# A change to a kernel

A Trainium2 kernel in raw Bass. Each change is traced through the code before it is run; then its result is given, and at the end why.

## The inputs

The reference program's inputs, by name, type and shape:

~~~text
L0_attn_a_hidden_states: float32 [2, 1024, 128]
L0_attn_a_Wq: float32 [128, 256]
L0_attn_a_Wk: float32 [128, 256]
L0_attn_a_Wv: float32 [128, 1024]
L0_attn_a_Wo: float32 [1024, 128]
L0_attn_b_rkv_w: float32 [768, 128]
L0_attn_b_out_w: float32 [128, 256]
L0_attn_b_time_decay: float32 [128]
L0_attn_b_time_first: float32 [128]
L0_attn_b_time_decay_rev: float32 [128]
L0_attn_b_time_first_rev: float32 [128]
L0_ffn_wqkv: float32 [2, 128, 1536]
L0_ffn_q_scale: float32 [2, 64]
L0_ffn_k_scale: float32 [2, 64]
L0_ffn_wo: float32 [2, 512, 128]
L0_ffn_ln_g: float32 [2, 128]
L0_ffn_ln_b: float32 [2, 128]
L0_ffn_w1: float32 [2, 128, 682]
L0_ffn_b1: float32 [2, 682]
L0_ffn_w2: float32 [2, 341, 128]
L0_ffn_b2: float32 [2, 128]
~~~

## The kernel

This version passes the check below. Parts that the changes do not touch are left out, as marked.

~~~python
import math
from contextlib import ExitStack
import numpy as np
import concourse.bass as bass
from concourse import mybir
B, N, D = 2, 1024, 128
P = 128
NT = N // P
TOK = B * N
CH = 512
NCH = TOK // CH
LN_EPS = 1e-5
AH, AF, AV = 16, 16, 64
HG = 4
# ... lines 15 to 19 left out
HID = int(D * 4 * 2 / 3)
HC = [(c * P, min(P, HID - c * P)) for c in range(-(-HID // P))]
NG = DEPTH * NT
# ... lines 23 to 35 left out
def shape_constants():
    ident = np.eye(P, dtype=np.float32)
    mean = np.full((P, P), 1.0 / D, np.float32)
# ... lines 39 to 68 left out
def build(nc, t_in, out):
    nc.disable_value_cache = True
    ctx = ExitStack()
    with ctx:
        def sem(name):
            return ctx.enter_context(nc.semaphore(name))
        def at_least(eng, s, value):
            if isinstance(value, int) and value <= 0:
                return
            eng.wait_ge(s, value)
# ... lines 79 to 83 left out
        y0 = sb("y0", [P, B, 1 + N])
# ... lines 85 to 89 left out
        ln_sqr = sb("ln_sqr", [P, 2, CH])
        ln_inv = sb("ln_inv", [P, 2, CH])
        wqkv = sb("wqkv", [P, DEPTH, 3 * INNER])
        mask = sb("mask", [P, NT, P], BF16)
        rot = sb("rot", [P, DEPTH, 4, NT, DH])
        gains = sb("gains", [P, 2, DEPTH, DH])
        dram = nc.dram_tensor("parts_dram", [2, 3, AH * AF, TOK], BF16, kind="Internal").ap()
        ld_x, ld_const = sem("ld_x"), sem("ld_const")
        ld_tab, ld_qkv, tab_done = sem("ld_tab"), sem("ld_qkv"), sem("tab_done")
        set_up, x_turned, x_in = sem("set_up"), sem("x_turned"), sem("x_in")
        ln_added, ln_centred, ln_squared = sem("ln_added"), sem("ln_centred"), sem("ln_squared")
        ln_var, ln_logged, ln_scaled, ln_done = (sem("ln_var"), sem("ln_logged"), sem("ln_scaled"),
                                                 sem("ln_done"))
        st = sem("stored")
        def y0_chunk(c):
            b, h = divmod(c * CH, N)
            return y0[:, b, 1 + h:1 + h + CH]
        def x_chunk(c):
            b, h = divmod(c * CH, N)
            return xT[:, b, h:h + CH]
        def ln_tensor(pe, n):
            base = NCH * n
            def variance(c):
                pe.wait_ge(ln_squared, base + c + 1)
                pe.matmul(ps[c][:, :], mean, ln_sqr[:, c % 2, :], start=True, stop=True).then_inc(ln_var, 1)
            for c in range(NCH):
                x_ready[n](pe, c)
                pe.matmul(ps[4 + c][:, :], centre, x_chunk(c), start=True, stop=True).then_inc(ln_centred, 1)
                if c >= 1:
                    variance(c - 1)
            variance(NCH - 1)
        def ln_scalar(act, n):
            base = NCH * n
            act.preload_act_table_set(EXP_SET)
            def inverse(c):
                act.wait_ge(ln_var, base + c + 1)
                if c >= 2:
                    act.wait_ge(ln_done, base + c - 1)
                act.activation(ln_inv[:, c % 2, :], ps[c][:, :], ACT.Ln, bias=eps_col[:, 0:1])\
                    .then_inc(ln_logged, 1)
                act.wait_ge(ln_logged, base + c + 1)
                act.activation(ln_inv[:, c % 2, :], ln_inv[:, c % 2, :], ACT.Exp, scale=-0.5)\
                    .then_inc(ln_scaled, 1)
            for c in range(NCH):
                act.wait_ge(ln_centred, base + c + 1)
                if c >= 2:
                    act.wait_ge(ln_var, base + c - 1)
                act.activation(ln_sqr[:, c % 2, :], ps[4 + c][:, :], ACT.Square).then_inc(ln_squared, 1)
                if c >= 1:
                    inverse(c - 1)
            inverse(NCH - 1)
        def ln_vector(dve, n):
            if n == 2:
                add_stream(dve)
            for c in range(NCH):
                dve.wait_ge(ln_scaled, NCH * n + c + 1)
                dve.tensor_tensor(y0_chunk(c), ps[4 + c][:, :], ln_inv[:, c % 2, :], ALU.mult)\
                    .then_inc(ln_done, 1)
            dve.wait_ge(ln_done, NCH * (n + 1))
        def normalise(n, eng):
            {nc.tensor: ln_tensor, nc.scalar: ln_scalar, nc.vector: ln_vector}[eng](eng, n)
        def add_stream(dve):
            for c in range(NCH):
                dve.tensor_tensor(x_chunk(c), x_chunk(c), y0_chunk(c), ALU.add).then_inc(ln_added, 1)
        y_done = sem("y_done")
        a_x = sem("a_x")
        r_x = sem("r_x")
        x_ready = [lambda e, c: e.wait_ge(x_in, c + 1),
                   lambda e, c: e.wait_ge(a_x, 2 * B * NHG),
                   lambda e, c: e.wait_ge(ln_added, c + 1),
                   lambda e, c: e.wait_ge(r_x, c + 1)]
        def load_first(sp):
            for c in range(NCH):
                sp.dma_start(x_tok[:, 4 * c:4 * c + 4, :],
                             t_in["x"].rearrange("b (t p) d -> p (b t) d", p=P)[:, 4 * c:4 * c + 4, :])\
                    .then_inc(ld_x, 16)
                if c == 0:
                    sp.dma_start(square[:, :, :], t_in["square"]).then_inc(ld_const, 16)
                    sp.dma_start(identB[:, :], t_in["identB"]).then_inc(ld_const, 16)
                    sp.dma_start(cols[:, :], t_in["cols"]).then_inc(ld_const, 16)
        def load_tables(sp):
            sp.dma_start(rot[:, 0], t_in["rot"]).then_inc(ld_tab, 16)
            sp.dma_start(rot[:, 1], t_in["rot"]).then_inc(ld_tab, 16)
            sp.dma_start(mask[:, :, :], t_in["mask"]).then_inc(ld_tab, 16)
            for l in range(DEPTH):
                for k, name in enumerate(("q_scale", "k_scale")):
                    sp.dma_start(gains[:, k, l, :], t_in[name][l:l + 1, :].to_broadcast([P, DH]))\
                        .then_inc(ld_tab, 16)
            sp.dma_start(wqkv[:, :, :], t_in["wqkv"].rearrange("l p n -> p l n")).then_inc(ld_qkv, 16)
        def set_constants(pool):
            pool.memset(eps_col[:, 0:1], LN_EPS).then_inc(set_up, 1)
            pool.memset(eps_col[:, 1:2], 0.5 * math.log(SS_SHIFT)).then_inc(set_up, 1)
            pool.memset(eps_col[:, 2:3], 1.0).then_inc(set_up, 1)
            pool.memset(y0[:, :, 0:1], 0.0).then_inc(set_up, 1)
        def scale_tables(pool):
            pool.wait_ge(ld_tab, 16 * (3 + 2 * DEPTH))
            HF = DH // 2
            for l in range(DEPTH):
                for k in range(2):
                    for i, lo, hi, g0 in ((k, 0, DH, 0), (2 + k, 0, HF, HF), (2 + k, HF, DH, 0)):
                        t_ = rot[:, l, i, :, lo:hi]
                        pool.tensor_tensor(t_, t_, gains[:, k, l, g0:g0 + hi - lo].unsqueeze(1)
                                           .to_broadcast([P, NT, hi - lo]), ALU.mult).then_inc(tab_done, 1)
        def turn_input(pe):
            pe.wait_ge(ld_const, 48)
            pe.wait_ge(ld_x, 16 * NCH)
            for c in range(NCH):
                for k in range(4):
                    last = pe.transpose(ps[c][:, k * P:(k + 1) * P], x_tok[:, 4 * c + k, :], ident)
                last.then_inc(x_turned, 1)
        def copy_input(act):
            act.wait_ge(set_up, 4)
            for c in range(NCH):
                act.wait_ge(x_turned, c + 1)
                act.copy(x_chunk(c), ps[c][:, :]).then_inc(x_in, 1)
        with ExitStack() as s0:
            x_tok = sb("x_tok", [P, TOK // P, D], stack=s0)
        start = dict(load_first=load_first, load_tables=load_tables, set_constants=set_constants,
                     scale_tables=scale_tables, turn_input=turn_input, copy_input=copy_input)
        linear_attention(nc, t_in, sb, sem, bank, ps, dram, xT, y0, ident, causal, weight, eps_col,
                         a_x, at_least, y0_chunk, ln_done, lambda eng: normalise(0, eng), start)
        F = ffn_sems(sem)
        def run_ffn(call, n):
            ffn(nc, t_in, sb, ps, F, call, y0, y_done, ident, centre, mean, identB, eps_col, cols, at_least,
                wqkv, mask, rot, ld_tab, ld_qkv, tab_done,
                lambda eng: normalise(n, eng))
        run_ffn(0, 1)
        rwkv(nc, t_in, sb, sem, bank, ps, xT, y0, cols, r_x,
             lambda eng: normalise(2, eng), lambda eng, c: eng.wait_ge(ln_done, 2 * NCH + c + 1))
        run_ffn(1, 3)
        store_out(nc, sb, sem, ps, out, xT, ident, st, add_stream,
                  lambda e, c: e.wait_ge(ln_added, NCH + c + 1))
def store_out(nc, sb, sem, ps, out, xT, ident, st, add_stream, x_ready):
    turned, copied = sem("out_turned"), sem("out_copied")
    with ExitStack() as stack:
        o_tok = sb("o_tok", [P, TOK // P, D], stack=stack)
        with nc.Block() as block:
            @block.tensor
            def _(pe):
                for c in range(NCH):
# ... lines 230 to 235 left out
            def _(act):
                for c in range(0, NCH, 2):
# ... lines 238 to 241 left out
            def _(dve):
                add_stream(dve)
                for c in range(1, NCH, 2):
# ... lines 245 to 247 left out
            def _(sp):
                for c in range(NCH):
# ... lines 250 to 252 left out
                sp.wait_ge(st, 16 * NCH)
def linear_attention(nc, t_in, sb, sem, bank, ps, parts, xT, y0, ident, causal, weight, eps_col,
                     a_x, at_least, y0_chunk, ln_done, normalise, start):
    NV = AV + 1
# ... lines 257 to 259 left out
    PAIR, HALF = 2, P // 2
# ... lines 261 to 286 left out
    with ExitStack() as stack:
# ... lines 288 to 304 left out
        def project_tokens(pe, b, v, at):
            t, r = divmod(v, 3)
            moving = wqk[:, :, :].rearrange("p a n -> p (a n)") if r == 0 else wv[:, (r - 1) * CH:r * CH]
            pe.matmul(at, y0[:, b, 1 + t * P:1 + (t + 1) * P], moving, start=True, stop=True).then_inc(tok_proj, 1)
        def take_tokens(eng, b, v, at):
            t, r = divmod(v, 3)
            eng.wait_ge(tok_proj, UNITS_B * b + v + 1)
            done = tok_by_act if eng is nc.scalar else tok_by_dve
            if r == 0:
                dst = x_ext[:, t].rearrange("p a h f -> p (a h) f")[:, :, 1:XF]
                src = at.rearrange("p (h f) -> p h f", f=AF)
                if eng is nc.scalar:
                    eng.activation(dst, src, ACT.Copy, scale=0.5).then_inc(done, 1)
                else:
                    eng.tensor_scalar(dst, src, 0.5, None, ALU.mult).then_inc(done, 1)
            else:
                copy = eng.copy if eng is nc.scalar else eng.tensor_copy
                copy(values[:, t, 8 * (r - 1):8 * r, 0:AV], at.rearrange("p (h e) -> p h e", h=8)).then_inc(done, 1)
        def tokens_taken(eng, b, v):
            n = b * UNITS_B + v
            eng.wait_ge((tok_by_act, tok_by_dve)[n % 2], n // 2 + 1)
# ... lines 326 to 329 left out
        def features(eng, main, rest_, x, done):
            lead = [list(d) for d in x.ap][:-1]
            for out, (lo, hi) in zip((main, rest_), PARTS_OF):
                own = x[:, :, lo:hi].unsqueeze(3).to_broadcast([P, HG, hi - lo, REACH])
                reach = bass.AP(tensor=x.tensor, offset=x.offset + lo, ap=[*lead, [1, hi - lo], [1, REACH]])
                out = out[:, :, 0:(hi - lo) * REACH].rearrange("p h (i d) -> p h i d", d=REACH)
                last = eng.tensor_tensor(out, own, reach, ALU.mult)
            last.then_inc(done, 1)
        with ExitStack() as early:
            part = sb("part", [P, 4, 3, 2, CH], BF16, early)
            rest = sb("rest", [P, 2, CH], F32, early)
            NQK = 4 * NCH
            with nc.Block() as block:
# ... lines 343 to 364 left out
                def _(pool):
                    start["set_constants"](pool)
                    pool.memset(values[:, :, :, AV:NV], 1.0).then_inc(ones_in, 1)
                    for at in (0, XF):
                        pool.memset(x_ext[:, :, :, :, at:at + 1], 1.0).then_inc(ones_in, 1)
# ... lines 370 to 372 left out
                def _(pe):
                    start["turn_input"](pe)
                    normalise(pe)
                    pe.wait_ge(ld_w, 48)
                    pe.wait_ge(ln_done, NCH)
# ... lines 378 to 381 left out
                    for u in range(NQK):
                        c, g = divmod(u, 4)
                        at_least(pe, r1_done, u - 3)
# ... lines 385 to 390 left out
                def _(act):
# ... lines 392 to 395 left out
                    normalise(act)
# ... lines 397 to 409 left out
                def _(dve):
# ... lines 411 to 414 left out
                    normalise(dve)
                    for u in range(NQK):
                        dve.wait_ge(p1_done, u + 1)
                        at_least(dve, p3_done, u - 1)
# ... lines 419 to 427 left out
        wo = s("a_wo", [P, AH * AV // P, D])
# ... lines 429 to 447 left out
        with nc.Block() as block:
# ... lines 449 to 457 left out
            def _(pool):
                def key_features(n):
                    s_, j, hg = place(n)
                    if j == NT - 1:
                        return
                    b = s_ // NHG
                    pool.wait_ge(x_wrapped, b * NT + j + 1)
                    made = keys_with(n) - 1
                    at_least(pool, updated, made - 1)
# ... lines 467 to 479 left out
            def _(pe):
                def scores(n):
                    s_, j, hg = place(n)
                    if j == 0:
                        pe.wait_ge(stacked[s_ % 2], (s_ // 2 + 1) * (16 * 2 * len(PAIRS)))
                    at_least(pe, squared, n - 1)
                    for h in range(HG):
                        last = pe.matmul(score_bank[n % 2][:, h * P:(h + 1) * P],
                                         k_stack[0:KROWS, s_ % 2, h, j * P:(j + 1) * P],
                                         q_stack[0:KROWS, s_ % 2, h, j * P:(j + 1) * P],
                                         start=True, stop=True, skip_group_check=True)
                    last.then_inc(scored, 1)
                def own_tile(n):
                    s_, j, hg = place(n)
                    pe.wait_ge(masked, n + 1)
                    at_least(pe, y_out, n)
# ... lines 496 to 502 left out
                def earlier_tiles(n):
                    s_, j, hg = place(n)
# ... lines 505 to 523 left out
                def update(n):
                    s_, j, hg = place(n)
# ... lines 526 to 529 left out
                    at_least(pe, state_out, made)
# ... lines 531 to 535 left out
                    for h in range(HG):
                        at = (HG + h % PAIR) * NV
                        last = pe.matmul(state_bank[REST * h:REST * (h + 1), at:at + NV],
# ... lines 539 to 541 left out
                def turn_features(n):
# ... lines 543 to 546 left out
                    at_least(pe, f_main_out, i - 1)
# ... lines 548 to 550 left out
                    at_least(pe, f_rest_out, i - 1)
                    at_least(pe, y_copied, n - 2)
                    pe.transpose(rest_at, rest_q[:, i % 2].rearrange("p h f -> p (h f)"), ident).then_inc(f_rest_turned, 1)
                def turn_y(n):
# ... lines 555 to 557 left out
                    at_least(pe, y_copied, n)
# ... lines 559 to 561 left out
                def output(g, c):
                    if g < 0:
                        return
                    s_, half = divmod(g, 2)
                    if c == 0:
                        pe.wait_ge(ld_wo, 16)
                        pe.wait_ge(y_copied, s_ * NT + (half + 1) * (NT // 2))
                        at_least(pe, a_x, g)
                    last = pe.matmul(out_bank, wo[:, 2 * (s_ % NHG) + c, :],
# ... lines 571 to 577 left out
                for n in range(ALL):
                    s_, j, hg = place(n)
# ... lines 580 to 586 left out
                    if j in (5, 6):
                        output(2 * s_, j - 5)
                    if j in (1, 2):
                        output(2 * s_ - 1, j - 1)
                    if n == ALL // B - 1:
                        pe.wait_ge(y_out, n + 1)
                        pe.wait_ge(f_main_out, queries_with(n))
                        pe.wait_ge(a_x, 2 * s_ + 1)
# ... lines 595 to 604 left out
            def _(act):
                def take_state(n):
                    s_, j, hg = place(n)
# ... lines 608 to 620 left out
                def take_rest(n):
# ... lines 622 to 625 left out
                    at_least(act, y_turned, n - 1)
                    act.activation(f_rest[:, i % 2], rest_at, ACT.Copy, scale=weight[:, 1:2]).then_inc(f_rest_out, 1)
                def square(n):
# ... lines 629 to 631 left out
                    at_least(act, masked, n - 1)
                    act.activation(sq[:, n % 2], score_bank[n % 2].rearrange("p (h n) -> p h n", h=HG),
                                   ACT.Square, bias=eps_col[:, 2:3], scale=0.25).then_inc(squared, 1)
                def copy_y(n):
                    if n < 0:
                        return
                    s_, j, hg = place(n)
                    act.wait_ge(y_turned, n + 1)
                    at_least(act, heads_out, 2 * (s_ - 1) + j // (NT // 2) + 1)
# ... lines 641 to 655 left out
            def _(dve):
                def mask_own(n):
# ... lines 658 to 660 left out
                    at_least(dve, y_summed, n - 1)
# ... lines 662 to 664 left out
                def query_features(n):
                    if n >= ALL or n % NT == 0:
                        return
                    s_, j, hg = place(n)
                    i = queries_with(n)
                    dve.wait_ge(x_wrapped, s_ // NHG * NT + j + 1)
                    at_least(dve, f_rest_turned, i - 2)
                    x = x_ext[:, j, 0, hg * HG:(hg + 1) * HG, :]
                    features(dve, feat_q[:, i % 2], rest_q[:, i % 2], x, fq_in)
                def normalise_tile(n):
# ... lines 675 to 681 left out
                    at_least(dve, y_turned, n - 1)
# ... lines 683 to 685 left out
                def add_heads(g):
                    s_, half = divmod(g, 2)
                    dve.wait_ge(heads_out, g + 1)
                    dst = xT[:, s_ // NHG, half * CH:(half + 1) * CH]
# ... lines 690 to 693 left out
                for n in range(ALL):
                    s_, j, hg = place(n)
# ... lines 696 to 699 left out
                    if j == 7:
                        add_heads(2 * s_)
                    if j == 3 and s_:
                        add_heads(2 * s_ - 1)
# ... lines 704 to 709 left out
def ffn_sems(sem):
    names = """ld_wo ld_w1 ld_w2 set_up h_in qk_done qkv_done qk_squared v_out v_mixed_0 v_mixed_1 ss_in ss_clipped ss_log
        qk_inv qk_rotated qk_summed qk_normed qk_turned q_out k_out sim_done max_done exp_done sum_inv p_normed
# ... lines 713 to 715 left out
def ffn(nc, t_in, sb, ps, S, call, y0, y_done, ident, centre, mean, identB, eps_col, cols, at_least,
        wqkv, mask, rot, ld_tab, ld_qkv, tab_done, normalise):
    G0 = call * NG
    with ExitStack() as stack:
# ... lines 720 to 722 left out
        wo = s("wo", [P, INNER // P, D])
        w1 = s("w1", [P, 2 * HID])
        w2 = s("w2", [P, len(HC), D])
# ... lines 726 to 730 left out
        rot_b = s("rot_b", [P, B, 2 * INNER])
        v_nat = s("v_nat", [P, 2, B, INNER])
        v_mix = s("v_mix", [P, 2, B, INNER])
        qT = s("qT", [P, 2, B, HEADS // 2, P])
        kT = s("kT", [P, 2, B, HEADS // 2, P])
        neg_max = s("neg_max", [P, B, 2, HEADS // 2])
        prob = s("prob", [P, B, HEADS, P])
        p_sum = s("p_sum", [P, B, HEADS])
        p_inv = s("p_inv", [P, B, HEADS])
        probT = s("probT", [P, B, HEADS, P])
        oT = s("oT", [P, 2, HEADS // 2, B, P])
        h2 = s("h2", [P, B, P])
        c_sq = s("c_sq", [P, B * P])
        v_log = s("v_log", [P, B * P])
        v_inv = s("v_inv", [P, B * P])
        normed = s("normed", [P, B * P])
        hn = s("hn", [P, B * P])
        gel = s("gel", [P, len(HC), B * P])
        hid = s("hid", [P, len(HC), B * P])
        BP = B * P
        wqkv_flat = wqkv.rearrange("p l n -> p (l n)")
        rot_flat = rot.rearrange("p l i t d -> p (l i t d)")
        qk_bank = ps[0:2]
        v_bank = ps[2]
        sim_bank = ps[3:5]
        turn_bank = ps[5:7]
        m_bank = ps[7]
        hid_bank = [ps[2], *turn_bank]
        HORDER = (1, 2, 0)
        def slots(eng, stage):
            stage(0, 0, True, False, False, False)
            stage(1, 1, True, True, False, False)
            stage(2, 0, True, True, True, False)
            stage(3, 1, True, True, True, True)
            with eng.Fori(2, NG // 2) as pair:
                stage(eng.snap(pair * 2), 0, True, True, True, True)
                stage(eng.snap(pair * 2 + 1), 1, True, True, True, True)
            stage(NG, 0, False, True, True, True)
            stage(NG + 1, 1, False, False, True, True)
            stage(NG + 2, 0, False, False, False, True)
        def run(on, *calls):
            if on:
                for f, *args in calls:
                    f(*args)
        def known(eng, value):
            return value if isinstance(value, int) else eng.snap(value)
        def cap(value, most):
            return min(value, most) if isinstance(value, int) else value
        def w(eng, name, value):
            total = G0 * PER[name] + value
            at_least(eng, S[name], total)
        PER = dict(h_in=2, qk_done=4, qkv_done=2, qk_squared=4, v_out=2, v_mixed_0=16, v_mixed_1=16, ss_in=2, ss_clipped=2, ss_log=2,
                   qk_inv=2, qk_rotated=2, qk_summed=2, qk_normed=2, qk_turned=4, q_out=2, k_out=2, sim_done=4,
                   max_done=4, exp_done=4, sum_inv=2, p_normed=2, p_turned=4, p_out_lo=2, p_out_hi=2, pv_done=2,
                   o_out_0=1, o_out_1=1, wo_done=1, mid_done=1, h2_in=2, centred=1, squared=1, var_done=1,
                   var_log=1, var_inv=1, normed=1, affine=1, hid_mm=3, gelu_done=3, hid_done=3, w2_done=1)
        def mixed(eng, g, par):
# ... lines 788 to 793 stand in the diff
                def load_wo(l):
                    sp.dma_start(wo[:, :, :], t_in["wo"][l].rearrange("(c p) n -> p c n", p=P))\
                        .then_inc(S["ld_wo"], 16)
                def load_w1(l):
                    sp.dma_start(w1[:, :], t_in["w1"][l]).then_inc(S["ld_w1"], 16)
                def load_w2(l):
                    full = HID // P
                    sp.dma_start(w2[:, 0:full, :], t_in["w2"][l, 0:full * P, :]
                                 .rearrange("(c p) n -> p c n", p=P)).then_inc(S["ld_w2"], 16)
                    sp.dma_start(w2[0:HC[-1][1], full, :], t_in["w2"][l, full * P:HID, :]).then_inc(S["ld_w2"], 16)
                load_wo(0)
                load_w1(0)
                load_w2(0)
                def stage(g, par):
                    w(sp, "v_out", 2 * g + 2)
                    w(sp, "pv_done", 2 * g - 2)
                    for rows, src in ((slice(0, WIN), par), (slice(WIN, P), 1 - par)):
                        sp.dma_start(v_mix[rows, par], v_nat[rows, src]).then_inc(S[f"v_mixed_{par}"], 16)
                last = NT + 2
                for g in range(4):
                    stage(g, g % 2)
                with sp.Fori(2, last // 2) as pair:
                    stage(sp.snap(pair * 2), 0)
                    stage(sp.snap(pair * 2 + 1), 1)
                w(sp, "wo_done", NT)
                sp.wait_ge(S["ld_wo"], 16 * (2 * call + 1))
                load_wo(1)
                w(sp, "hid_mm", 3 * NT)
                sp.wait_ge(S["ld_w1"], 16 * (2 * call + 1))
                load_w1(1)
                w(sp, "w2_done", NT)
                sp.wait_ge(S["ld_w2"], 32 * (2 * call + 1))
                load_w2(1)
                with sp.Fori(last // 2, NG // 2) as pair:
                    stage(sp.snap(pair * 2), 0)
                    stage(sp.snap(pair * 2 + 1), 1)
            @block.tensor
            def _(pe):
                def stage(g, par, on1, on2, on3, on4):
                    if on2:
                        g2, par2 = g - 1, 1 - par
                    if on3:
                        g3, par3 = g - 2, par
                    if on4:
                        g4 = g - 3
                    if on1:
                        layer1 = known(pe, g // NT * (3 * INNER))
                    def project(b, parts=(0, 1, 2)):
                        if b == 0:
                            w(pe, "h_in", 2 * g + 2)
                        if 0 in parts:
                            w(pe, "qk_rotated", 2 * g + b)
                        for k in parts:
                            bank = (*qk_bank, v_bank)[k]
                            if k == 2:
                                w(pe, "v_out", 2 * g + b)
                                if b == 0:
# ... lines 851 to 853 left out
                            last = pe.matmul(bank[:, :], h[:, par, b, :],
                                             wqkv_flat[:, bass.ds(layer1 + k * INNER, INNER)],
                                             start=True, stop=True)
                            last.then_inc(S["qkv_done" if k == 2 else "qk_done"], 1)
                    def similar(b):
# ... lines 859 to 863 left out
                        for half in range(2):
                            pe.matmul(sim_bank[half][:, :].rearrange("p (h n) -> p h n", h=4), identB[:, :],
                                      mask.rearrange("p t n -> p (t n)")[:, bass.ds(off, P)].unsqueeze(1)
# ... lines 867 to 881 left out
                    def turn_qk(b, m):
                        w(pe, "qk_normed", 2 * m + b + 1)
# ... lines 884 to 902 left out
                    def attend(b, m, slot):
# ... lines 904 to 907 left out
                        else:
                            w(pe, "o_out_0", m + 1)
                            if on4:
                                at_least(pe, y_done, G0 + g4 + 1)
# ... lines 912 to 931 left out
                    def take_mean_off():
                        w(pe, "h2_in", 2 * g3 + 2)
                        if on1:
# ... lines 935 to 968 left out
                    run(on1, (project, 0))
                    run(on4, *((hidden, c) for c in HORDER))
                    run(on2, (similar, 0))
                    run(on3, (turn_p, 1, g - 2))
                    run(on4, (down,))
                    run(on1, (project, 1))
                    run(on3, (attend, 1, g - 2, par))
                    run(on2, (turn_qk, 1, g - 1))
                    run(on3, (out_proj,))
                    run(on2, (similar, 1))
                    run(on3, (take_mean_off,))
                    run(on2, (turn_p, 0, g - 1))
                    run(on3, (variance,))
                    run(on1, (turn_qk, 0, g))
                    run(on2, (attend, 0, g - 1, 1 - par))
                normalise(pe)
# ... lines 985 to 989 left out
            def _(act):
                def stage(g, par, on1, on2, on3, on4):
                    if on2:
                        g2, par2 = g - 1, 1 - par
                    if on3:
                        g3, par3 = g - 2, par
                    if on4:
                        g4 = g - 3
                        cols_b1 = [known(act, g4 // NT * (2 * len(HC)) + (COL_B1 + len(HC) + c)) for c in HORDER]
# ... lines 999 to 1004 left out
                    def norms(b, g):
# ... lines 1006 to 1008 left out
                        w(act, "qk_normed", 2 * g + b - 1)
# ... lines 1010 to 1018 left out
                                last = act.activation(prob[:, b, hd, :], sim_bank[half][:, hh * P:(hh + 1) * P],
                                                      ACT.Exp, bias=neg_max[:, b, half, hh:hh + 1],
                                                      accum_out=p_sum[:, b, hd:hd + 1])
                            last.then_inc(S["exp_done"], 1)
                    def square_centred():
                        w(act, "centred", g3 + 1)
                        w(act, "var_done", g3)
                        act.activation(c_sq[:, :], v_bank[:, BP:2 * BP], ACT.Square).then_inc(S["squared"], 1)
                    def inverse_std():
                        w(act, "var_done", g3 + 1)
                        act.activation(v_log[:, :], v_bank[:, 0:BP], ACT.Ln, bias=eps_col[:, 0:1])\
                            .then_inc(S["var_log"], 1)
                        w(act, "var_log", g3 + 1)
                        w(act, "normed", g3)
                        act.activation(v_inv[:, :], v_log[:, :], ACT.Exp, scale=-0.5).then_inc(S["var_inv"], 1)
                    def copy_qk(b, m, slot):
                        w(act, "qk_turned", 4 * m + 2 * b + 1)
                        w(act, "sim_done", 4 * m - 6 + 2 * b)
                        act.copy(qT[:, slot, b, :, :], turn_bank[0][:, :].rearrange("p (c n) -> p c n", n=P))\
                            .then_inc(S["q_out"], 1)
                        w(act, "qk_turned", 4 * m + 2 * b + 2)
                        w(act, "sim_done", 4 * m - 2 + 2 * b)
                        act.copy(kT[:, slot, b, :, :], turn_bank[1][:, :].rearrange("p (c n) -> p c n", n=P))\
                            .then_inc(S["k_out"], 1)
                    def copy_p(b, m):
                        w(act, "p_turned", 4 * m + 2 * b + 1)
                        w(act, "pv_done", 2 * m + b - 1)
                        act.copy(probT[:, b, 0:4, :], turn_bank[0][:, :].rearrange("p (c n) -> p c n", n=P))\
                            .then_inc(S["p_out_lo"], 1)
                    def gelu(i):
                        c = HORDER[i]
                        w(act, "hid_mm", 3 * g4 + i + 1)
                        w(act, "hid_done", 3 * g4 - 2 + i)
                        m = HC[c][1]
                        act.activation(gel[0:m, i, :], hid_bank[c][0:m, BP:2 * BP], ACT.Gelu,
                                       bias=cols[0:m, bass.ds(cols_b1[i], 1)]).then_inc(S["gelu_done"], 1)
                    def copy_o():
                        w(act, "pv_done", 2 * g3 + 1)
                        w(act, "wo_done", g3 - 1)
                        act.copy(oT[:, par3, :, 0, :], m_bank[:, :].rearrange("p (c n) -> p c n", n=P))\
                            .then_inc(S["o_out_0"], 1)
                    run(on1, (square_qk, 0))
                    run(on4, (act.preload_act_table_set, GELU_SET), (gelu, 0), (gelu, 1), (gelu, 2))
                    run(on3, (copy_o,))
                    run(on4, (act.preload_act_table_set, EXP_SET))
                    run(on2, (norms, 1, g - 1))
                    run(on3, (copy_p, 1, g - 2))
                    run(on2, (softmax, 0, (0, 1)))
                    run(on1, (square_qk, 1))
                    run(on2, (copy_qk, 1, g - 1, 1 - par))
                    run(on1, (norms, 0, g))
                    run(on3, (square_centred,))
                    run(on2, (copy_p, 0, g - 1))
                    run(on3, (inverse_std,))
                    run(on2, (softmax, 1, (0, 1)))
                    run(on1, (copy_qk, 0, g, par))
                normalise(act)
# ... lines 1076 to 1089 stand in the diff
                        at4 = known(dve, g4 % NT * P + 1)
                        col_g, col_b, col_b2 = (known(dve, g4 // NT + c) for c in (COL_LN_G, COL_LN_B, COL_B2))
                        cols_b1 = [known(dve, g4 // NT * (2 * len(HC)) + (COL_B1 + c)) for c in HORDER]
                    if on3:
# ... lines 1094 to 1103 stand in the diff
                        if b == 0:
                            mixed(dve, g - 1, 1 - par)
                        dve.tensor_copy(v_nat[:, par, b, :], v_bank[:, :]).then_inc(S["v_out"], 1)
                    def rotate(b, k):
                        if k == 0:
                            w(dve, "qk_turned", 4 * g + 2 * b - 2)
                        w(dve, "qk_squared", 4 * g + 2 * b + k + 1)
                        x = qk_bank[k][:, :].rearrange("p (h d) -> p h d", d=DH)
                        ra = rot_a[:, b, k * INNER:(k + 1) * INNER].rearrange("p (h d) -> p h d", d=DH)
                        rb = rot_b[:, b, k * INNER:(k + 1) * INNER].rearrange("p (h d) -> p h d", d=DH)
                        HF = DH // 2
                        def tab(i, lo, hi):
                            return rot_flat[:, bass.ds(tab1 + (i * NT * DH + lo), hi - lo)]\
                                .unsqueeze(1).to_broadcast([P, HEADS, hi - lo])
                        dve.tensor_tensor(ra, x, tab(k, 0, DH), ALU.mult)
                        dve.tensor_tensor(rb[:, :, 0:HF], x[:, :, HF:DH], tab(2 + k, 0, HF), ALU.mult)
                        last = dve.tensor_tensor(rb[:, :, HF:DH], x[:, :, 0:HF], tab(2 + k, HF, DH), ALU.mult)
                        if k == 1:
                            last.then_inc(S["qk_rotated"], 1)
                    def norms(b, g):
                        w(dve, "qk_squared", 4 * g + 2 * b + 2)
                        w(dve, "ss_log", 2 * g + b - 1)
                        dve.tensor_reduce(ss[:, b, 0, :], qk_sq[:, :].rearrange("p (h d) -> p h d", d=DH),
                                          AX.X, ALU.add).then_inc(S["ss_in"], 1)
                        w(dve, "ss_in", 2 * g + b + 1)
                        dve.tensor_scalar(ss[:, b, 1, :], ss[:, b, 0, :], 1e-24, None, ALU.max)\
                            .then_inc(S["ss_clipped"], 1)
                    def maxima(b):
                        for half in range(2):
                            w(dve, "sim_done", 4 * g2 + 2 * b + half + 1)
                            dve.tensor_reduce(neg_max[:, b, half, :],
                                              sim_bank[half][:, :].rearrange("p (h n) -> p h n", n=P),
                                              AX.X, ALU.max, negate=True).then_inc(S["max_done"], 1)
                    def invert_sums(b, m):
                        w(dve, "exp_done", 4 * m + 2 * b + 2)
                        dve.reciprocal(p_inv[:, b, :], p_sum[:, b, :]).then_inc(S["sum_inv"], 1)
                    def copy_p(b, m):
                        w(dve, "p_turned", 4 * m + 2 * b + 2)
                        dve.tensor_copy(probT[:, b, 4:8, :], turn_bank[1][:, :].rearrange("p (c n) -> p c n", n=P))\
                            .then_inc(S["p_out_hi"], 1)
                    def copy_o():
                        w(dve, "pv_done", 2 * g3 + 2)
                        dve.tensor_copy(oT[:, par3, :, 1, :], m_bank[:, :].rearrange("p (c n) -> p c n", n=P))\
                            .then_inc(S["o_out_1"], 1)
                    def add_attention():
                        w(dve, "wo_done", g3 + 1)
                        at = bass.ds(at3_1, P)
                        dve.tensor_tensor(y1[:, :, at], y0[:, :, at],
                                          m_bank[:, 0:BP].rearrange("p (b n) -> p b n", b=B), ALU.add)\
                            .then_inc(S["mid_done"], 1)
                        w(dve, "mid_done", g3 + 1)
                        w(dve, "centred", g3)
                        shifted(dve, h2, y1, at3, S["h2_in"])
                    def normalise_mid():
                        w(dve, "var_inv", g4 + 1)
                        w(dve, "hid_mm", 3 * g4)
                        dve.tensor_tensor(normed[:, :], v_bank[:, BP:2 * BP], v_inv[:, :], ALU.mult)\
                            .then_inc(S["normed"], 1)
                        w(dve, "normed", g4 + 1)
                        dve.tensor_scalar(hn[:, :], normed[:, :], cols[:, bass.ds(col_g, 1)],
                                          cols[:, bass.ds(col_b, 1)], ALU.mult, ALU.add).then_inc(S["affine"], 1)
                    def gate(i):
                        c = HORDER[i]
                        if i == 0:
                            w(dve, "w2_done", g4)
                        w(dve, "gelu_done", 3 * g4 + i + 1)
                        m = HC[c][1]
                        dve.scalar_tensor_tensor(hid[0:m, c, :], hid_bank[c][0:m, 0:BP],
                                                 cols[0:m, bass.ds(cols_b1[i], 1)],
                                                 gel[0:m, i, :], ALU.add, ALU.mult).then_inc(S["hid_done"], 1)
                    def give_out():
                        w(dve, "h_in", cap(2 * g4 + 4, 2 * NG))
                        w(dve, "w2_done", g4 + 1)
                        at = bass.ds(at4, P)
# ... lines 1178 to 1184 stand in the diff
                    run(on1, (copy_values, 0), (rotate, 0, 0))
                    run(on4, (gate, 0), (gate, 1), (gate, 2))
                    run(on1, (rotate, 0, 1))
                    run(on2, (maxima, 0))
                    run(on4, (give_out,))
                    run(on3, (copy_p, 1, g - 2))
                    run(on1, (norms, 0, g))
                    run(on2, (invert_sums, 0, g - 1))
                    run(on3, (copy_o,))
                    run(on1, (copy_values, 1), (rotate, 1, 0))
                    run(on3, (add_attention,))
                    run(on1, (rotate, 1, 1))
                    run(on2, (copy_p, 0, g - 1), (maxima, 1))
                normalise(dve)
                dve.wait_ge(S["set_up"], 3 * (call + 1))
                dve.wait_ge(tab_done, 6 * DEPTH)
                slots(dve, stage)
# ... lines 1202 to 1208 stand in the diff
                    def scale_qk(b, g):
                        w(pool, "qk_summed", 2 * g + b + 1)
                        w(pool, "qk_inv", 2 * g + b + 1)
                        pool.tensor_tensor(rot_a[:, b, :].rearrange("p (h d) -> p h d", d=DH),
                                           rot_b[:, b, :].rearrange("p (h d) -> p h d", d=DH),
                                           qk_scale[:, b, :].unsqueeze(2).to_broadcast([P, 2 * HEADS, DH]), ALU.mult)\
                            .then_inc(S["qk_normed"], 1)
                    def scale_probs(b, m):
                        w(pool, "sum_inv", 2 * m + b + 1)
# ... lines 1218 to 1228 stand in the diff
                pool.wait_ge(S["set_up"], 3 * (call + 1))
                slots(pool, stage)
def rwkv(nc, t_in, sb, sem, bank, ps, xT, y0, cols, r_x, normalise, y_ready):
    NSEQ = 2 * B
    HALVES = N // CH
    R, K, V = range(3)
    MOST = 40.0
    def pair(k):
        return bank[:, 2 * k:2 * k + 2, :]
    home = {(K, 0): 0, (K, 1): 1, (V, 0): 2, (R, 0): 3, (R, 1): 3, (R, 2): 3, (R, 3): 3, (K, 2): 0, (V, 1): 2,
            (K, 3): 1, (V, 2): 2, (V, 3): 2}
    groups = list(home)
    names = """ld_w ld_out projected const_in max_scanned apart clipped kept_in first_in gate_in values_new values_old
        den_scanned num_scanned bot_in top_in gated log_in inv_in mixed out_done""".split()
    S = {n: sem("r_" + n) for n in names}
    with ExitStack() as stack:
        def s(name, shape, dt=F32):
            return sb("r_" + name, shape, dt, stack)
        w_in = s("w_in", [P, 6 * D])
        w_out = s("w_out", [P, 2, D])
        decay = s("decay", [P, 2])
        rise = s("rise", [P, 2])
        room = s("room", [P, 2])
        most = s("most", [P, 1])
        open_ = s("open", [P, NSEQ, N])
        mx = s("mx", [P, 2, 1 + N])
        apart = s("apart", [P, 2, N])
        ex = s("ex", [P, 2, 3, N])
        E1S, E2S, E2 = range(3)
        ev = s("ev", [P, 2, 2, N])
        num = s("num", [P, 2, 1 + N])
        den = s("den", [P, 2, 1 + N])
        bot = s("bot", [P, 2, N])
        mixed = s("mixed", [P, NSEQ, N])
        def in_time(what, q):
            flat = pair(home[what, q]).rearrange("p h n -> p (h n)")
            return flat if q % 2 == 0 else flat[:, ::-1]
        def wait_projected(eng, what, q):
            eng.wait_ge(S["projected"], HALVES * (groups.index((what, q)) + 1))
        with nc.Block() as block:
            @block.sync
            def _(sp):
                sp.dma_start(w_in[:, :], t_in["r_w"]).then_inc(S["ld_w"], 16)
                sp.dma_start(w_out[:, :, :], t_in["r_out"].rearrange("(c p) n -> p c n", p=P))\
                    .then_inc(S["ld_out"], 16)
            @block.tensor
            def _(pe):
                normalise(pe)
                pe.wait_ge(S["ld_w"], 16)
                y_ready(pe, NCH - 1)
                for what, q in groups:
                    b, d = divmod(q, 2)
                    if what == K and q >= 2:
                        pe.wait_ge(S["apart"], q - 1)
                    if what == V and q >= 1:
                        pe.wait_ge(S["values_old"], q)
                    if what == R and q >= 1:
                        pe.wait_ge(S["gate_in"], q)
                    at = (3 * d + what) * D
                    for h in range(HALVES):
                        pe.matmul(pair(home[what, q])[:, h, :], w_in[:, at:at + D],
                                  y0[:, b, 1 + h * CH:1 + (h + 1) * CH], start=True, stop=True)\
# ... lines 1291 to 1301 left out
            def _(act):
                normalise(act)
# ... lines 1304 to 1341 left out
            def _(dve):
                normalise(dve)
# ... lines 1344 to 1427 left out
def _columns(inputs):
    cols = np.zeros((P, COLS), np.float32)
    for at, name in ((COL_LN_G, "L0_ffn_ln_g"), (COL_LN_B, "L0_ffn_ln_b"), (COL_B2, "L0_ffn_b2")):
        cols[:, at:at + DEPTH] = np.asarray(inputs[name]).T
# ... lines 1432 to 1439 left out
def kernel(**inputs):
# ... lines 1441 to 1450 left out
    out = nc.dram_tensor("out", (B, N, D), F32, kind="ExternalOutput").ap()
# ... lines 1452 to 1454 left out
~~~

## The check

Each version is built for the chip and then run in the instruction-level simulator with its race detector on. The run must end, and the outputs must be finite and agree with the reference within bounds. A version can fail by a data race, a semaphore race, a deadlock, NaN or inf, wrong values, a read of memory that it has not written, or a refusal by the build. The simulator fills memory that was never written with NaN and refuses most reads of bytes that still belong to an earlier tile.

## Change 1, to the kernel above

~~~diff
--- before.py
+++ after.py
@@ -788,6 +788,9 @@
             if isinstance(g, int) and g < 0:
                 return
             w(eng, f"v_mixed_{par}", g * 16 + (32 if par == 0 else 16))
+        def shifted(eng, out, buf, at, s_):
+            eng.tensor_copy(out[0:D // 2], buf[0:D // 2, :, bass.ds(at + 1, P)]).then_inc(s_, 1)
+            eng.tensor_copy(out[D // 2:D], buf[D // 2:D, :, bass.ds(at, P)]).then_inc(s_, 1)
         with nc.Block() as block:
             @block.sync
             def _(sp):
@@ -1076,14 +1079,10 @@
                 slots(act, stage)
             @block.vector
             def _(dve):
-                def shifted(eng, out, buf, at, s_):
-                    eng.tensor_copy(out[0:D // 2], buf[0:D // 2, :, bass.ds(at + 1, P)]).then_inc(s_, 1)
-                    eng.tensor_copy(out[D // 2:D], buf[D // 2:D, :, bass.ds(at, P)]).then_inc(s_, 1)
                 def stage(g, par, on1, on2, on3, on4):
                     if on2:
                         g2, par2 = g - 1, 1 - par
                     if on1:
-                        at1 = known(dve, g % NT * P)
                         tab1 = known(dve, g // NT * (4 * NT * DH) + g % NT * DH)
                     if on4:
                         g4 = g - 3
@@ -1094,10 +1093,6 @@
                         g3, par3 = g - 2, par
                         at3 = known(dve, g3 % NT * P)
                         at3_1 = known(dve, at3 + 1)
-                    def take_in():
-                        at_least(dve, y_done, G0 + g - 3)
-                        w(dve, "qkv_done", 2 * g - 2)
-                        shifted(dve, h[:, par], y0, at1, S["h_in"])
                     def copy_values(b):
                         w(dve, "qkv_done", 2 * g + b + 1)
                         w(dve, "pv_done", 2 * g - 3 + b)
@@ -1178,7 +1173,6 @@
                         dve.scalar_tensor_tensor(y0[:, :, at], m_bank[:, 0:BP].rearrange("p (b n) -> p b n", b=B),
                                                  cols[:, bass.ds(col_b2, 1)], y1[:, :, at], ALU.add, ALU.add)\
                             .then_inc(y_done, 1)
-                    run(on1, (take_in,))
                     run(on4, (normalise_mid,))
                     run(on2, (norms, 1, g - 1))
                     run(on3, (invert_sums, 1, g - 2))
@@ -1202,7 +1196,13 @@
             @block.gpsimd
             def _(pool):
                 def stage(g, par, on1, on2, on3, on4):
-                    def sum_halves(b):
+                    if on1:
+                        at1 = known(pool, g % NT * P)
+                    def take_in():
+                        at_least(pool, y_done, G0 + g - 3)
+                        w(pool, "qkv_done", 2 * g - 2)
+                        shifted(pool, h[:, par], y0, at1, S["h_in"])
+                    def sum_halves(b, g):
                         w(pool, "qk_rotated", 2 * g + b + 1)
                         pool.tensor_tensor(rot_b[:, b, :], rot_a[:, b, :], rot_b[:, b, :], ALU.add)\
                             .then_inc(S["qk_summed"], 1)
@@ -1218,11 +1218,13 @@
                         pool.tensor_tensor(prob[:, b], prob[:, b],
                                            p_inv[:, b, :].unsqueeze(2).to_broadcast([P, HEADS, P]), ALU.mult)\
                             .then_inc(S["p_normed"], 1)
+                    run(on1, (take_in,))
+                    run(on2, (sum_halves, 1, g - 1))
                     run(on3, (scale_probs, 1, g - 2))
                     run(on2, (scale_qk, 1, g - 1))
-                    run(on1, (sum_halves, 0))
+                    run(on1, (sum_halves, 0, g))
                     run(on2, (scale_probs, 0, g - 1))
-                    run(on1, (scale_qk, 0, g), (sum_halves, 1))
+                    run(on1, (scale_qk, 0, g))
                 pool.memset(kT[:, 1], 0.0).then_inc(S["set_up"], 1)
                 pool.memset(v_nat[:, 1], 0.0).then_inc(S["set_up"], 1)
                 pool.memset(y1[:, :, 0:1], 0.0).then_inc(S["set_up"], 1)
~~~

### Trace

1. Hunks in order.
   - 788: `shifted` moves up to `ffn` scope, so any engine's block can call it. It is two copies, partitions 0 to 63 from column `at + 1` and partitions 64 to 127 from column `at`, each incrementing its semaphore by 1.
   - 1076 and 1094: the vector block loses `shifted`, `at1` and `take_in` (waits on `y_done` and `qkv_done`; reads `y0`, writes `h[:, par]`, increments `h_in`).
   - 1178: `run(on1, (take_in,))` leaves the head of the vector stage.
   - 1202: the gpsimd block gains `at1` and `take_in`; `sum_halves` takes `g` as an argument.
   - 1218: the Pool stage order becomes `take_in(g)`, `sum_halves(1, g-1)`, `scale_probs(1, g-2)`, `scale_qk(1, g-1)`, `sum_halves(0, g)`, `scale_probs(0, g-1)`, `scale_qk(0, g)`. No PSUM bank, shape or semaphore constant changes.

2. Hunk 788, names and legality. `shifted` still serves `add_attention` on the vector engine with `h2`, `y1`, `at3`. On Pool the operands are `h` and `y0`, both handled as SBUF; the copies start at partitions 0 and 64, and neither touches PSUM, which GPSIMD could not access. `at1 = known(pool, g % NT * P)` snaps on the engine that uses it. Largest column read: at1 = 7·128 = 896, `at + 1` = 897, so 897 to 1024 within 1025 columns. In bounds.

3. Hunk 1218, the moved `sum_halves(1)`. Stage 0 has on2 False, so only b = 0 is summed there. Stage 1 sums (1, 0), then scales (1, 0). At stage NG on1 is False and on2 True, which sums (1, NG-1). The order of `qk_summed` is (0,0), (1,0), (0,1), ..., and `scale_qk` waits for 2g + b + 1, so counts match: for (1, 0) it waits for 2, the second sum. Every tile is summed once.

4. Can the new Pool order form a cycle? `take_in(g)` waits for `y_done` of g - 3, which is `give_out` of tile g - 4 in vector stage g - 1.
   - That `give_out` waits for `h_in` 2(g-4) + 4 = 2g - 4, supplied by `take_in(g-3)`. It waits for `w2_done` g - 3, from `down` in PE stage g - 1.
   - Before `down`, PE runs `turn_p(1, g-3)`, which depends on `scale_probs(1, g-3)`, issued in Pool stage g - 1. It also runs `similar(0)` for g - 2, fed through `turn_qk(0, g-2)` by `scale_qk(0, g-2)` in Pool stage g - 2. Both lie before Pool stage g.
   - `qkv_done` 2g - 2 covers the value projections through tile g - 2, issued in PE stage g - 2.
   - `sum_halves(1, g-1)` waits for `qk_rotated` 2g, given by `rotate(1, 1)` in vector stage g - 1. The last consumer, `turn_qk(1, g-1)`, sits in PE stage g.
   For g = 2 the `y_done` value is -1 in call 0 and skipped; for g = 15 it is 12. No cycle appears in the printed lines.

5. Reuse of `h[:, par]`. Tile g overwrites tile g - 2, and `w(pool, "qkv_done", 2 * g - 2)` holds Pool until both value projections of g - 2 are done. Lines 851 to 853 are left out, so whether some other call reads `h` later is not shown; the printed call `project` uses default parts 0, 1, 2 with the value part last. The old vector version used the same pair of numbers with a cross-engine wait, and nothing in the pair depended on the engine.

6. Steady state of `y0`. For the second layer, g = 8 reads tile 0's columns; `y_done` must cover tile 0's `give_out`, and the wait asks for G0 + 5, so tiles 0 to 4 are written. In the other direction `give_out` waits on `h_in` of tile g4 + 1 before overwriting, a real semaphore. These accesses remain ordered across Pool and vector.

7. The first trips, and what the removed position supplied. Who writes `y0` before the first `take_in`? Inside `ffn`, the vector block runs `normalise(dve)`, which is `ln_vector`: `dve.tensor_tensor(y0_chunk(c), ps[4 + c][:, :], ln_inv[:, c % 2, :], ALU.mult)` for c = 0 to 3, closed by `dve.wait_ge(ln_done, NCH * (n + 1))`. In call 0, n = 1, so that wait is for `ln_done` 8. Formerly `take_in` followed it on the same engine, so the wait covered its reads.
   On Pool the whole prologue is printed: three memsets of `kT`, `v_nat` and `y1`, then `pool.wait_ge(S["set_up"], 3 * (call + 1))`, then `slots(pool, stage)`. The three increments are Pool's own. The dictionary in `normalise` has no entry for gpsimd.

8. Does a wait inside `take_in` supply the order instead? Call 0, G0 = 0, g = 0: `at_least(pool, y_done, 0 + 0 - 3)` has value -3 and returns; `w(pool, "qkv_done", -2)` returns as well. So the copies read `y0[0:64, :, 1:129]` and `y0[64:128, :, 0:128]`, both batches, with nothing but Pool's own `set_up` 3 before them. Chunks 0 and 2 of `normalise(1)` write columns 1 to 512 of those batches from the vector engine in the same block. No path from `ln_done` reaches Pool.
   g = 1 also has no wait: `y_done` -2, `qkv_done` 0. Could block entry order it? The writes are in the same `nc.Block()`, so no boundary lies between.

9. Call 1: G0 = NG, and `y_done` NG - 3 and `qkv_done` 2·NG - 2 were already met by call 0. The read races there with `normalise(3)` too. Engines are independent streams that synchronise only through semaphores, as the Trainium skill's architecture overview states, so the unordered pair is real.

10. Consequence in values: Pool would probably copy the first normalisation's leftover `y0`, finite but stale, so wrong outputs would follow. The race itself is certain on every schedule, because no semaphore path joins the two accesses, and it is met first, in the first feed-forward block. The reordering of sums and the later tiles hold. The forecast is a data race on `y0` between Pool's `take_in` and the vector engine's layer-norm writes.

Verdict before the run: it fails with a data race (chance of passing: 3 in 100).

### Result

The version failed with a data race.

~~~text
RaceCondition: Single-core race (core 0)
WRITE(y0) without proper synchronization with prior op READ(y0) which is Pool instruction #160, but this WRITE is only synchronized with Pool instructions through #156.
Prior Instruction I-11330 :  PL TensorCopy wait:S[f_set_up]>=3 out=[dt.float32@h_0_set:[[512, 64], [1, 256]]] in=[dt.float32@y0_set+1:[[2050, 64], [1025, 2], [1, 128]]]  update:S[f_h_in]++1
Current Instruction I-9617 : DVE TensorTensor wait:S[ln_scaled]>=5 out=[dt.float32@y0_set+1:[[2050, 128], [1, 512]]] in=[dt.float32@bank_set+2048:[[4096, 128], [1, 512]], dt.float32@ln_inv_set:[[1024, 128], [1, 512]]] op=AluOpType.mult  update:S[ln_done]++1
~~~

## Trying a fix

Steps 7 and 8 found it. I-11330 is the first copy of `shifted` in `take_in(0)`, behind only `f_set_up` >= 3. I-9617 waits for `ln_scaled` 5 = 4·1 + 0 + 1: chunk 0 of `normalise(1)`. Pool needs `ln_done` NCH * (n + 1) before its stages, in both calls.

~~~diff
--- before.py
+++ after.py
@@ -147,6 +147,9 @@
                     .then_inc(ln_done, 1)
             dve.wait_ge(ln_done, NCH * (n + 1))
+        def ln_pool(pool, n):
+            pool.wait_ge(ln_done, NCH * (n + 1))
         def normalise(n, eng):
-            {nc.tensor: ln_tensor, nc.scalar: ln_scalar, nc.vector: ln_vector}[eng](eng, n)
+            {nc.tensor: ln_tensor, nc.scalar: ln_scalar, nc.vector: ln_vector,
+             nc.gpsimd: ln_pool}[eng](eng, n)
         def add_stream(dve):
             for c in range(NCH):
@@ -1229,4 +1232,5 @@
                 pool.memset(v_nat[:, 1], 0.0).then_inc(S["set_up"], 1)
                 pool.memset(y1[:, :, 0:1], 0.0).then_inc(S["set_up"], 1)
+                normalise(pool)
                 pool.wait_ge(S["set_up"], 3 * (call + 1))
                 slots(pool, stage)
~~~

Pool now waits for `ln_done` 8 in call 0 and 16 in call 1, so all four chunk writes precede its first copy. The memsets stay ahead of the wait, and the normalisation needs nothing from Pool's block, so no cycle arises. Later, `y_done` and `h_in` order the copies against `give_out` both ways. What remains is a fault the race hid, perhaps in left-out readers of `h` or Pool's registers; a pass is likely. Chance of passing: 88 in 100.

The patched version failed with a data race.

~~~text
RaceCondition: Serialization hazard (Pool instruction with Q7 core 4 reading SBUF partitions 64-79 then Pool instruction with Q7 core 0 reading SBUF partitions 64-79): the earlier instruction is Pool instruction #163 and engine Pool is only synchronized with Pool instructions through #162 when the current instruction issues; two Q7 cores both reading, or both writing, the same 16 SBUF partitions at the same time can corrupt data and hang the Pool engine (seen on trn2 hardware). Make the Pool engine wait for the earlier instruction's completion before it issues the current one.
Earlier instruction:
I-11337 :  PL TensorTensor wait:S[f_qk_inv]>=1 out=[dt.float32@rot_a_0_set:[[2048, 128], [1, 1024]]] in=[dt.float32@rot_b_0_set:[[2048, 128], [1, 1024]], dt.float32@qk_scale_0_set:[[32, 128], [1, 16], [0, 64]]] op=AluOpType.mult  update:S[f_qk_normed]++1
Current instruction:
[cut]
~~~

### A second try, on top of the first

The `y0` fault is gone; a second one that it hid shows. I-11337 is `scale_qk(0, 0)`: it waits for `f_qk_inv` 1 and starts at partition 0, so Q7 core 4 serves partitions 64-79. The current instruction is cut. Core 0 on 64-79 fits the second copy of `shifted` in `take_in(1)`, the next Pool instruction that starts at partition 64. Change 1 put that copy on Pool through `run(on1, (take_in,))`. Pool knows #162 complete, not #163. Before `take_in(g)`, `scale_qk` has run once in stage 0 and twice per later stage: `qk_normed` 2g - 1. The same slip follows the copy: `sum_halves(1, g-1)` starts at partition 0, and its `qk_rotated` 2g says nothing of tile g's copies. Pool must wait for `h_in` 2g + 2 there.

~~~diff
--- before.py
+++ after.py
@@ -1205,5 +1205,7 @@
                         at_least(pool, y_done, G0 + g - 3)
                         w(pool, "qkv_done", 2 * g - 2)
+                        w(pool, "qk_normed", 2 * g - 1)
                         shifted(pool, h[:, par], y0, at1, S["h_in"])
+                        w(pool, "h_in", 2 * g + 2)
                     def sum_halves(b, g):
                         w(pool, "qk_rotated", 2 * g + b + 1)
~~~

Both waits count increments of Pool instructions already issued, so neither can add a cycle. The first covers `scale_qk(0, g-1)` and all Pool work before it; the second covers both copies before any instruction from partition 0. In call 1 the offset G0 makes the first wait 2·NG - 1, already met, and `set_up` 6 covers the memsets. The two copies serve disjoint partitions. The residual risk is a further hidden race or register use in left-out code. Chance of passing: 88 in 100.

The patched version passed the check.

The run confirms both repairs together; the patched version was not run on a chip. It cures the faults and keeps `take_in` on Pool. No run tested the `h_in` wait alone, though the code calls for it from g = 1. At g = 0 `sum_halves(0, 0)` is already ordered through `qk_rotated` 1. The first copy starts at partition 0 and did not need the `qk_normed` wait, so its overlap with `scale_qk` is given up.

## Why change 1 failed

For the first fault the deciding rule is from the Trainium skill's architecture overview: engines run in parallel and synchronise only through semaphores. Before the change `take_in` stood on the vector engine behind `dve.wait_ge(ln_done, NCH * (n + 1))`. A chip would be harmed: Pool can copy the earlier `y0`, or a mix of old and new (not run).

For the second, the rule is from the Trainium skill's "GPSIMD Engine Reference": consecutive Pool instructions are no barrier between Q7 cores, since each core goes on when its own share is done. The cores are counted from an operand's start partition, so a copy that starts at 64 gives core 0 the partitions that core 4 serves in an instruction that starts at 0. Before the change the printed Pool instructions of these stages all started at partition 0, and each core kept to its own partitions; the vector engine, which ran the split copies, has no Q7 cores.

The trace in hindsight. The forecast was right about the first fault. Steps 7 and 8 decided it.

Step 8 is false in one place: "No path from `ln_done` reaches Pool". `sum_halves(0, 0)` in Pool stage 0 waits for `qk_rotated` 1, which the vector engine gives after its `ln_done` wait, so g = 1 is ordered though its own waits are skipped; only g = 0 is exposed.

The trace missed the second fault. Step 2 names the start partitions 0 and 64 but tests the copies only for column bounds and PSUM, and step 10's "The reordering of sums and the later tiles hold" fails: from g = 1 on, `take_in` needed order against Pool's own instructions.

Step 9's race in call 1 follows from the code but was not run; the patched version closes it with `ln_done` 16. Step 5 leaves unprinted lines open. Step 10's leftover values were a guess about data.

To carry over. When work moves to another engine, list the waits that its old queue position supplied, the end of a prologue included, and check the first trip, where waits with non-positive values vanish. On Pool, compare start partitions with the instructions before and after, and wait for completion where they differ, both instructions read or both write the same partitions, and no wait or drain orders the two already.
